# A change to a kernel

A Trainium2 kernel in Tile. Each change is traced through the code before it is run; then its result is given, and at the end why.

## The inputs

From the reference program:

~~~python
kernel_name = 'mk_adaln_ffn_d1_seqx_r2_b56b73'
~~~

The reference program's inputs, by name, type and shape:

~~~text
x: float32 [16, 512, 512]
fside_Bx1x1024x16_0: float32 [16, 1, 512, 16]
cond_1024: float32 [16, 512]
L0_cond_W: float32 [512, 512]
L0_cond_fc_bias: float32 [512]
L0_ffn_w_router: float32 [512, 16]
L0_ffn_b_router: float32 [16]
L0_ffn_w1: float32 [2048, 512]
L0_ffn_b1: float32 [2048]
L0_ffn_w2: float32 [512, 2048]
L0_ffn_b2: float32 [512]
~~~

## The kernel

This version passes the check below.

~~~python
from contextlib import ExitStack
import concourse.bass as bass
import concourse.tile as tile
from concourse import mybir
from concourse.masks import make_identity
from concourse._compat import with_exitstack
F32 = mybir.dt.float32
BF16 = mybir.dt.bfloat16
I32 = mybir.dt.int32
U32 = mybir.dt.uint32
AF = mybir.ActivationFunctionType
ALU = mybir.AluOpType
AX = mybir.AxisListType
PSUM = bass.MemoryType.PSUM
DRAM = bass.MemoryType.DRAM
P = 128
TOP_K = 4
T = 128
LOG_T = 7
@with_exitstack
def adaln_ffn_kernel(
    ctx: ExitStack,
    tc: tile.TileContext,
    x: bass.AP,
    fside: bass.AP,
    cond: bass.AP,
    cond_wT: bass.AP,
    fc_bias: bass.AP,
    w_router: bass.AP,
    b_router: bass.AP,
    w1T: bass.AP,
    b1: bass.AP,
    w2T: bass.AP,
    b2: bass.AP,
    out: bass.AP,
):
    nc = tc.nc
    B, S, D = x.shape
    R = fside.shape[3]
    E = w_router.shape[1]
    H = w1T.shape[1]
    NC = S // P
    ND = D // P
    PB = S * TOP_K // T
    KEPT = 2
    WW = ND * P + 4 + D
    Q = 4
    CE = NC * E
    N = B * S
    NSLOT = E * N
    AHEAD = 22
    NT = B * PB + E - 1
    NTC = -(-(NT - AHEAD) // P)
    assert H == E * P and S == NC * P and D == ND * P and T == 1 << LOG_T and ND == NC == 4
    assert B % Q == 0 and B > 2 * Q and AHEAD <= min(P, Q * PB - (E - 1))
    x_v = x.rearrange("b (p c) d -> b p c d", c=NC)
    out_v = out.rearrange("b (p c) d -> b p c d", c=NC)
    const = ctx.enter_context(tc.tile_pool(name="const", bufs=1))
    dram = ctx.enter_context(tc.tile_pool(name="dram", bufs=1, space=DRAM))
    ps_t = ctx.enter_context(tc.tile_pool(name="ps_t", bufs=2, space=PSUM))
    ps_w = ctx.enter_context(tc.tile_pool(name="ps_w", bufs=2, space=PSUM))
    ps_m = ctx.enter_context(tc.tile_pool(name="ps_m", bufs=2, space=PSUM))
    ps_s = ctx.enter_context(tc.tile_pool(name="ps_s", bufs=2, space=PSUM))
    g_d = dram.tile([NSLOT, D], I32, name="g_d")
    y_d = dram.tile([NSLOT, D], I32, name="y_d")
    SYNC = mybir.DependencyInfo(mybir.DependencyClass.Sync, mybir.DependencyReason.DATA)
    def alone(ins):
        tc.declare_no_dep(ins.ins, group="put_g", reason="disjoint rows of the lists")
        tc.declare_no_dep(ins.ins, group="get_g", reason="the tiles that run ahead are full")
        tc.add_to_no_dep_group("put_g", ins.ins)
    small = ctx.enter_context(tc.tile_pool(name="small", bufs=2))
    vp = ctx.enter_context(tc.tile_pool(name="vp", bufs=2))
    gtp = ctx.enter_context(tc.tile_pool(name="gtp", bufs=5))
    xp = ctx.enter_context(tc.tile_pool(name="xp", bufs=KEPT))
    to_put = ExitStack()
    one = to_put.enter_context(tc.tile_pool(name="one", bufs=1, side="right"))
    gp = to_put.enter_context(tc.tile_pool(name="gp", bufs=2, side="right"))
    st1 = ExitStack()
    up = st1.enter_context(tc.tile_pool(name="up", bufs=1))
    wp = st1.enter_context(tc.tile_pool(name="wp", bufs=2))
    xs, vs = {}, {}
    def load(b):
        vs[b] = vp.tile([P, ND, R], F32, tag="v", name=f"v_{b}")
        nc.sync.dma_start(out=vs[b], in_=fside[b, 0].rearrange("(k p) r -> p k r", p=P))
        xs[b] = xp.tile([P, NC, D], F32, tag="x", name=f"x_{b}")
        nc.sync.dma_start(out=xs[b], in_=x_v[b])
    load(0)
    wc = const.tile([P, ND, D], F32, name="wc")
    nc.scalar.dma_start(out=wc, in_=cond_wT.rearrange("(k p) o -> p k o", p=P))
    fc_n = const.tile([ND, P], F32, name="fc_n")
    nc.gpsimd.dma_start(out=fc_n, in_=fc_bias.rearrange("(k p) -> k p", p=P))
    cond_n = const.tile([B, D], F32, name="cond_n")
    nc.gpsimd.dma_start(out=cond_n, in_=cond)
    wr = const.tile([P, ND, E], F32, name="wr")
    nc.gpsimd.dma_start(out=wr, in_=w_router.rearrange("(k p) e -> p k e", p=P))
    br = const.tile([P, E], F32, name="br")
    nc.gpsimd.dma_start(out=br, in_=b_router.partition_broadcast(P))
    b1_n = const.tile([E, P], F32, name="b1_n")
    nc.gpsimd.dma_start(out=b1_n, in_=b1.rearrange("(e p) -> e p", p=P))
    b2_b = const.tile([P, D], F32, name="b2_b")
    nc.gpsimd.dma_start(out=b2_b, in_=b2.partition_broadcast(P))
    if B > 1:
        load(1)
    wall = const.tile([P, E, WW], F32, name="wall")
    nc.gpsimd.memset(wall[:, :, ND * P : ND * P + 4], 0.0)
    w1_v = w1T.rearrange("(k p) h -> p k h", p=P)
    w2_v = w2T.rearrange("(e p) d -> p e d", p=P)
    def load_w(e):
        nc.sync.dma_start(
            out=wall[:, e, 0 : ND * P].rearrange("p (k j) -> p k j", j=P), in_=w1_v[:, :, e * P : (e + 1) * P]
        )
        nc.sync.dma_start(out=wall[:, e, ND * P + 4 : WW], in_=w2_v[:, e, :])
    ident = const.tile([P, P], F32, name="ident")
    make_identity(nc, ident)
    col_i = const.tile([P, P], I32, name="col_i")
    nc.gpsimd.iota(col_i, pattern=[[1, P]], base=0, channel_multiplier=0)
    row_i = const.tile([P, NTC], I32, name="row_i")
    nc.gpsimd.iota(row_i, pattern=[[P, NTC]], base=0, channel_multiplier=1)
    rest_i = const.tile([P, NTC], I32, name="rest_i")
    nc.gpsimd.iota(
        rest_i, pattern=[[-T * P, NTC]], base=NSLOT + (B * PB - AHEAD - 1) * T, channel_multiplier=-T
    )
    off_i = const.tile([P, E], I32, name="off_i")
    nc.gpsimd.iota(off_i, pattern=[[N, E]], base=0, channel_multiplier=0)
    col = const.tile([P, P], F32, name="col")
    nc.vector.tensor_copy(col, col_i)
    row = const.tile([P, NTC], F32, name="row")
    nc.vector.tensor_copy(row, row_i)
    upper = const.tile([P, P], BF16, name="upper")
    nc.vector.tensor_scalar(upper, col, row[:, 0:1], None, ALU.is_gt)
    ones = const.tile([P, P], BF16, name="ones")
    nc.vector.memset(ones, 1.0)
    ZB = 4
    zero = const.tile([P, ZB * D], F32, name="zero")
    nc.gpsimd.memset(zero, 0.0)
    def clear(i):
        nc.sync.dma_start(out=g_d[NSLOT - i * T : NSLOT - (i - 1) * T, :], in_=zero[:, 0:D].bitcast(I32))
    off = const.tile([P, E], F32, name="off")
    nc.vector.tensor_copy(off, off_i)
    free = const.tile([P, E], F32, name="free")
    nc.vector.tensor_copy(free, off_i)
    cum = const.tile([P, 1 + B * CE], F32, name="cum")
    nc.vector.memset(cum[:, 0:1], 0.0)
    first_q = const.tile([P, B * CE], F32, name="first_q")
    full = const.tile([P, E], F32, name="full")
    left = const.tile([P, E], F32, name="left")
    begun_by = const.tile([P, E], F32, name="begun_by")
    nc.vector.memset(begun_by, 0.0)
    row_t = [const.tile([P, 1], I32, name="row_a"), const.tile([P, NTC], I32, name="row_b")]
    blk_t = [const.tile([P, 1], I32, name="blk_a"), const.tile([P, NTC], I32, name="blk_b")]
    pt = ps_t.tile([P, 512], F32, tag="t", name="pt_fc")
    nc.tensor.transpose(pt[:, :ND], fc_n, ident[:ND, :ND])
    fcT = const.tile([P, ND], F32, name="fcT")
    nc.vector.tensor_copy(fcT, pt[:, :ND])
    pt = ps_t.tile([P, 512], F32, tag="t", name="pt_cond")
    for k in range(ND):
        nc.tensor.transpose(pt[:, k * B : (k + 1) * B], cond_n[:, k * P : (k + 1) * P], ident[:B, :B])
    biasT = const.tile([P, ND, B], F32, name="biasT")
    nc.vector.tensor_tensor(
        biasT,
        pt[:, : ND * B].rearrange("p (k b) -> p k b", b=B),
        fcT.unsqueeze(2).to_broadcast([P, ND, B]),
        ALU.add,
    )
    pt = ps_t.tile([P, 512], F32, tag="t", name="pt_b1")
    nc.tensor.transpose(pt[:, :E], b1_n, ident[:E, :E])
    nc.vector.tensor_copy(wall[:, :, ND * P], pt[:, :E])
    wes, xTs, gTs, grs, ohs, pres = {}, {}, {}, {}, {}, {}
    slot = const.tile([P, B, NC, TOP_K], I32, name="slot")
    uTs, uss, pls, pus = {}, {}, {}, {}
    RG = P // ND
    v4 = const.tile([P, ND, ND, RG], F32, name="v4")
    nc.gpsimd.memset(v4, 0.0)
    def spread_v(b):
        nc.scalar.copy(v4[:, :, :, 0:R], vs[b].unsqueeze(2).to_broadcast([P, ND, ND, R]))
    def turn_v(b):
        pu = ps_s.tile([P, ND, P], F32, tag="s", name=f"pu_{b}")
        for k in range(ND):
            nc.tensor.transpose(pu[:, k, :], v4[:, k].rearrange("p i r -> p (i r)"), ident)
        pus[b] = pu
    def weights(b):
        wes[b] = wp.tile([P, ND, D], F32, tag="we", name=f"we_{b}")
        pws = []
        for k in range(ND):
            pool, tag = ((ps_t, "t"), (ps_w, "w"))[k // 2]
            pws.append(pool.tile([P, D], F32, tag=tag, name=f"pw_{b}_{k}"))
            at = slice(k * RG, k * RG + R)
            nc.tensor.matmul(pws[k], lhsT=uTs[b][at, k * P : (k + 1) * P], rhs=uss[b][at, :], start=True, stop=True)
        for k in range(ND):
            nc.vector.tensor_tensor(wes[b][:, k, :], pws[k], wc[:, k, :], ALU.add)
    def turn_x(b, k):
        pt = ps_t.tile([P, NC, P], F32, tag="t", name=f"ptx_{b}_{k}")
        for c in range(NC):
            nc.tensor.transpose(pt[:, c, :], xs[b][:, c, k * P : (k + 1) * P], ident)
        t = wp.tile([P, S], F32, tag=f"xT{k}", name=f"xT_{b}_{k}")
        nc.vector.tensor_copy(t, pt.rearrange("p c t -> p (c t)"))
        xTs[b, k] = t
    pms = {}
    def cond_half(b, h):
        o = h // 2
        if h % 2 == 0:
            pms[o] = ps_m.tile([P, S], F32, tag="m", name=f"pc_{b}_{o}")
        for k in range(h % 2 * ND // 2, (h % 2 + 1) * ND // 2):
            ins = nc.tensor.matmul(
                pms[o], lhsT=wes[b][:, k, o * P : (o + 1) * P], rhs=xTs[b, k], start=(k == 0), stop=(k == ND - 1)
            )
        if h % 2:
            gelu(b, o, pms[o])
        return ins
    def gelu(b, o, pm):
        gTs[b, o] = gp.tile([P, S], F32, tag=f"g{o}", name=f"gT_{b}_{o}")
        nc.scalar.activation(gTs[b, o], pm, AF.Gelu, bias=biasT[:, o, b : b + 1])
    CG = P // ND
    wr_g = const.tile([P, ND, CG], F32, name="wr_g")
    nc.gpsimd.memset(wr_g, 0.0)
    nc.vector.tensor_copy(wr_g[:, :, 0:E], wr)
    pick4 = const.tile([P, E], F32, name="pick4")
    nc.vector.tensor_reduce(pick4, ident.rearrange("p (k e) -> p e k", e=CG)[:, 0:E, :], AX.X, ALU.add)
    parts = {}
    def logits_in(b):
        pa = ps_s.tile([P, S], F32, tag="s", name=f"pa_{b}")
        for k in range(ND):
            nc.tensor.matmul(
                pa[k * CG : (k + 1) * CG, :], lhsT=wr_g[:, k, :], rhs=gTs[b, k], start=True, stop=True,
            )
        parts[b] = one.tile([P, S], F32, tag="parts", name=f"parts_{b}")
        nc.scalar.copy(parts[b], pa)
    def logits(b):
        pls[b] = ps_s.tile([P, NC, E], F32, tag="s", name=f"pl_{b}")
        for c in range(NC):
            nc.tensor.matmul(pls[b][:, c, :], lhsT=parts[b][:, c * P : (c + 1) * P], rhs=pick4, start=True, stop=True)
    prs, exs = {}, {}
    def route_in(b):
        pr = one.tile([P, NC, E], F32, tag="pr", name=f"pr_{b}")
        nc.vector.tensor_tensor(pr, pls[b], br.unsqueeze(1).to_broadcast([P, NC, E]), ALU.add)
        mx = small.tile([P, NC], F32, tag="mx", name=f"mx_{b}")
        nc.vector.tensor_reduce(mx, pr, AX.X, ALU.max)
        nc.vector.tensor_tensor(pr, pr, mx.unsqueeze(2).to_broadcast([P, NC, E]), ALU.subtract)
        exs[b] = small.tile([P, NC, E], F32, tag="ex", name=f"ex_{b}")
        nc.scalar.activation(exs[b], pr, AF.Exp)
    def route(b):
        route_a(b)
        route_b(b)
        route_c(b)
    tis = {}
    def route_a(b):
        ex = exs[b]
        sm = small.tile([P, NC], F32, tag="sm", name=f"sm_{b}")
        nc.vector.tensor_reduce(sm, ex, AX.X, ALU.add)
        rs = small.tile([P, NC], F32, tag="rs", name=f"rs_{b}")
        nc.vector.reciprocal(rs, sm)
        nc.vector.tensor_tensor(ex, ex, rs.unsqueeze(2).to_broadcast([P, NC, E]), ALU.mult)
        top = small.tile([P, NC, 8], F32, tag="top", name=f"top_{b}")
        ti = tis[b] = small.tile([P, NC, 8], U32, tag="ti", name=f"ti_{b}")
        for c in range(NC):
            nc.vector.max(top[:, c, :], ex[:, c, :])
            nc.vector.max_index(ti[:, c, :], top[:, c, :], ex[:, c, :])
    def route_b(b):
        ti = tis[b]
        tf = small.tile([P, NC, TOP_K], F32, tag="tf", name=f"tf_{b}")
        nc.vector.tensor_copy(tf, ti[:, :, 0:TOP_K])
        oh = one.tile([P, NC, TOP_K, E], F32, tag="oh", name=f"oh_{b}")
        nc.vector.tensor_tensor(
            oh,
            tf.unsqueeze(3).to_broadcast([P, NC, TOP_K, E]),
            col[:, None, None, 0:E].to_broadcast([P, NC, TOP_K, E]),
            ALU.is_equal,
        )
        ohs[b] = oh
    def route_c(b):
        oh = ohs[b]
        mask = small.tile([P, NC, E], BF16, tag="mask", name=f"mask_{b}")
        with nc.allow_low_precision("counts of up to 4"):
            nc.vector.tensor_reduce(mask, oh.rearrange("p c j e -> p c e j"), AX.X, ALU.add)
        acc = small.tile([P, NC + 1, E], BF16, tag="acc", name=f"acc_{b}")
        nc.vector.memset(acc[:, 0, :], 0.0)
        for c in range(NC):
            nc.vector.tensor_tensor(acc[:, c + 1, :], acc[:, c, :], mask[:, c, :], ALU.add)
        ohs[b] = (oh, mask, acc)
    def turn_g(b, c):
        grs[b, c] = gp.tile([P, D], F32, tag=f"gr{c}", name=f"gr_{b}_{c}")
        pt = ps_t.tile([P, ND, P], F32, tag="t", name=f"ptg_{b}_{c}")
        for k in range(ND):
            nc.tensor.transpose(pt[:, k, :], gTs[b, k][:, c * P : (c + 1) * P], ident)
        if c % 2:
            nc.vector.tensor_copy(grs[b, c], pt.rearrange("p k f -> p (k f)"))
        else:
            nc.scalar.copy(grs[b, c], pt.rearrange("p k f -> p (k f)"))
    def count(q, ahead=False):
        n, at = Q * NC, Q * q * CE
        base = off if ahead else left
        v = first_q[:, at : at + n * E]
        w = v.rearrange("p (k e) -> p k e", e=E)
        nc.vector.tensor_tensor(
            w, lens[q].rearrange("p b c e -> p (b c) e"), base.unsqueeze(1).to_broadcast([P, n, E]), ALU.subtract
        )
        if ahead:
            nc.vector.tensor_tensor(w, w, full.unsqueeze(1).to_broadcast([P, n, E]), ALU.min)
        num = one.tile([P, n * E], I32, tag="num", name=f"num_{q}_{ahead}")
        nc.vector.tensor_scalar(num, v, float(T - 1), 0.0, ALU.add, ALU.max)
        nc.vector.tensor_scalar(num, num, LOG_T, None, ALU.logical_shift_right)
        has = one.tile([P, (n + 1) * E], F32, tag="has", name=f"has_{q}_{ahead}")
        nc.vector.tensor_copy(has[:, 0:E], begun_by)
        nc.vector.tensor_copy(has[:, E:], num)
        if not ahead:
            nc.vector.tensor_copy(begun_by, has[:, n * E :])
        nc.vector.tensor_tensor(v, has[:, E:], has[:, 0 : n * E], ALU.subtract)
        nc.vector.tensor_tensor_scan(
            cum[:, 1 + at : 1 + at + n * E], v, v, cum[:, at : at + 1], ALU.add, ALU.bypass
        )
        nc.vector.tensor_tensor(v, has[:, 0 : n * E], cum[:, at : at + n * E], ALU.subtract)
        nc.vector.tensor_scalar(v, v, float(T), None, ALU.mult)
        nc.vector.tensor_tensor(w, w, base.unsqueeze(1).to_broadcast([P, n, E]), ALU.add)
    def fill():
        fl = small.tile([P, E], F32, tag="fl", name="fl")
        nc.vector.tensor_tensor(fl, lens[0][:, Q - 1, NC - 1, :], off, ALU.subtract)
        fl_i = small.tile([P, E], I32, tag="fl_i", name="fl_i")
        nc.vector.tensor_copy(fl_i, fl)
        nc.vector.tensor_scalar(fl_i, fl_i, LOG_T, None, ALU.logical_shift_right)
        nc.vector.tensor_scalar(full, fl_i, float(T), None, ALU.mult)
    def take():
        n = Q * CE
        m = one.tile([P, (Q * NC + 1) * E], F32, tag="has", name="taken")
        nc.vector.tensor_scalar(m[:, 0 : n + 1], cum[:, 0 : n + 1], float(AHEAD), None, ALU.min)
        d = one.tile([P, Q * CE], F32, tag="own", name="taken_each")[:, 0:n]
        nc.vector.tensor_tensor(d, m[:, 1 : n + 1], m[:, 0:n], ALU.subtract)
        t = small.tile([P, E], F32, tag="fl", name="taken_list")
        nc.vector.tensor_reduce(t, d.rearrange("p (k e) -> p e k", e=E), AX.X, ALU.add)
        nc.vector.tensor_scalar(t, t, float(T), None, ALU.mult)
        nc.vector.tensor_tensor(left, off, t, ALU.add)
    pps, lens = {}, {}
    def rank(b):
        _, mask, acc = ohs[b]
        pp = pps[b] = ps_s.tile([P, 2 * NC + 1, E], F32, tag="s", name=f"pp_{b}")
        nc.tensor.matmul(
            pp[:, 0 : NC + 1, :].rearrange("p c e -> p (c e)"), lhsT=ones, rhs=acc.rearrange("p c e -> p (c e)"),
            start=True, stop=True,
        )
        inner = pp[:, NC + 1 :, :].rearrange("p c e -> p (c e)")
        nc.tensor.matmul(inner, lhsT=upper, rhs=mask.rearrange("p c e -> p (c e)"), start=True, stop=False)
        nc.tensor.matmul(
            inner, lhsT=ones, rhs=acc[:, 0:NC, :].rearrange("p c e -> p (c e)"), start=False, stop=True
        )
    def place(b):
        oh, pp = ohs[b][0], pps[b]
        at = free.unsqueeze(1).to_broadcast([P, NC, E])
        pos = one.tile([P, NC, E], F32, tag="pos", name=f"pos_{b}")
        nc.vector.tensor_tensor(pos, pp[:, NC + 1 :, :], at, ALU.add)
        q, i = divmod(b, Q)
        if i == 0:
            lens[q] = small.tile([P, Q, NC, E], F32, tag="len", name=f"len_{q}")
        nc.vector.tensor_tensor(lens[q][:, i], pp[:, 1 : NC + 1, :], at, ALU.add)
        nc.vector.tensor_copy(free, lens[q][:, i, NC - 1, :])
        nc.vector.tensor_tensor(oh, oh, pos.unsqueeze(2).to_broadcast([P, NC, TOP_K, E]), ALU.mult)
        sf = small.tile([P, NC, TOP_K], F32, tag="sf", name=f"sf_{b}")
        nc.vector.tensor_reduce(sf, oh, AX.X, ALU.add)
        nc.vector.tensor_copy(slot[:, b], sf)
    early = []
    def put(b, c, j, after):
        ins = nc.gpsimd.indirect_dma_start(
            out=g_d[:, :],
            out_offset=bass.IndirectOffsetOnAxis(ap=slot[:, b, c, j : j + 1], axis=0),
            in_=grs[b, c].bitcast(I32),
            in_offset=None,
        )
        tc.add_manual_dep(ins.ins, after.ins.name, SYNC, reason="spread over the products")
        alone(ins)
        if b < Q:
            early.append(ins.ins)
    ZL = P // E
    NZ = T // ZB // ZL
    pick_l = const.tile([P, E], F32, name="pick_l")
    nc.vector.tensor_reduce(pick_l, ident.rearrange("p (k e) -> p e k", e=E), AX.X, ALU.add)
    part_i = const.tile([P, NZ], I32, name="part_i")
    nc.gpsimd.iota(part_i, pattern=[[P, NZ]], base=0, channel_multiplier=1)
    nc.vector.tensor_scalar(part_i, part_i, E.bit_length() - 1, None, ALU.logical_shift_right)
    part = const.tile([P, NZ], F32, name="part")
    nc.vector.tensor_copy(part, part_i)
    zero_i = const.tile([P, 1 + NZ], I32, name="zero_i")
    def ends():
        both = one.tile([P, 2, E], F32, tag="both", name="both")
        nc.vector.tensor_scalar(both[:, 1, :], begun_by, float(T), None, ALU.mult)
        nc.vector.tensor_tensor(both[:, 1, :], both[:, 1, :], left, ALU.add)
        nc.vector.tensor_copy(both[:, 0, :], free)
        nc.vector.tensor_tensor(both, both, pick_l.unsqueeze(1).to_broadcast([P, 2, E]), ALU.mult)
        end = one.tile([P, 2], F32, tag="end", name="end")
        nc.vector.tensor_reduce(end, both, AX.X, ALU.add)
        up_i = small.tile([P, 1], I32, tag="up_i", name="up_i")
        nc.vector.tensor_scalar(up_i, end[:, 0:1], float(ZB - 1), None, ALU.add)
        nc.vector.tensor_scalar(up_i, up_i, ZB.bit_length() - 1, None, ALU.logical_shift_right)
        lim = small.tile([P, 2], F32, tag="lim", name="lim")
        nc.vector.tensor_scalar(lim[:, 0:1], up_i, float(ZB), None, ALU.mult)
        nc.vector.tensor_scalar(lim[:, 1:2], end[:, 1:2], 1.0 / ZB, None, ALU.mult)
        at = one.tile([P, 1 + NZ], F32, tag="at", name="at")
        nc.vector.tensor_scalar(at[:, 0:1], part[:, 0:1], end[:, 0:1], None, ALU.add)
        first_b = small.tile([P, 1], F32, tag="first_b", name="first_b")
        nc.vector.tensor_copy(first_b, up_i)
        nc.vector.tensor_scalar(at[:, 1:], part, first_b, None, ALU.add)
        skip = one.tile([P, 1 + NZ], F32, tag="skip", name="skip")
        nc.vector.tensor_scalar(skip[:, 0:1], at[:, 0:1], lim[:, 0:1], float(2 * NSLOT), ALU.is_ge, ALU.mult)
        nc.vector.tensor_scalar(skip[:, 1:], at[:, 1:], lim[:, 1:2], float(2 * NSLOT), ALU.is_ge, ALU.mult)
        nc.vector.tensor_tensor(at, at, skip, ALU.add)
        nc.vector.tensor_copy(zero_i, at)
    g_blocks = g_d.rearrange("(n r) d -> n (r d)", r=ZB)
    def put_zero(i, after):
        ins = nc.gpsimd.indirect_dma_start(
            out=g_blocks if i else g_d[:, :],
            out_offset=bass.IndirectOffsetOnAxis(ap=zero_i[:, i : i + 1], axis=0),
            in_=(zero if i else zero[:, 0:D]).bitcast(I32),
            in_offset=None,
            bounds_check=NSLOT // ZB - 1 if i else NSLOT - 1,
            oob_is_err=False,
        )
        tc.add_manual_dep(ins.ins, after.ins.name, SYNC, reason="spread over the products")
        alone(ins)
    tabs = {}
    def table_part(t, i, h, n):
        NP, m = (B if t else Q) * CE // n, NTC if t else 1
        if i == h == 0:
            tabs[t] = [small.tile([P, m, n], F32, tag=f"{k}{t}", name=f"{k}{t}") for k in ("rowf", "blk")]
        rowf, blk = tabs[t]
        at = h * NP
        le = one.tile([P, Q * CE], F32, tag="le", name=f"le_{t}_{i}_{h}")[:, 0:NP]
        own = one.tile([P, Q * CE], F32, tag="own", name=f"own_{t}_{i}_{h}")[:, 0:NP]
        nc.vector.tensor_scalar(le, cum[:, at : at + NP], row[:, i : i + 1], None, ALU.is_le)
        nc.vector.scalar_tensor_tensor(own, cum[:, at + 1 : at + 1 + NP], row[:, i : i + 1], le, ALU.is_gt, ALU.mult)
        nc.vector.tensor_tensor(
            le.rearrange("p (b e) -> p b e", e=E), own.rearrange("p (b e) -> p b e", e=E),
            col[:, None, 0:E].to_broadcast([P, NP // E, E]), ALU.mult,
        )
        nc.vector.tensor_reduce(blk[:, i, h : h + 1], le, AX.X, ALU.add)
        nc.vector.tensor_tensor(own, own, first_q[:, at : at + NP], ALU.mult)
        nc.vector.tensor_reduce(rowf[:, i, h : h + 1], own, AX.X, ALU.add)
    def table(t):
        n = NTC if t else 1
        row_s = small.tile([P, n], F32, tag=f"row_s{t}", name=f"row_s{t}")
        nc.vector.tensor_reduce(row_s, tabs[t][0], AX.X, ALU.add)
        blk_s = small.tile([P, n], F32, tag=f"blk_s{t}", name=f"blk_s{t}")
        nc.vector.tensor_reduce(blk_s, tabs[t][1], AX.X, ALU.add)
        step = small.tile([P, n], F32, tag=f"step{t}", name=f"step{t}")
        nc.vector.tensor_scalar(step, row[:, 0:n], float(T), None, ALU.mult)
        nc.vector.tensor_tensor(row_s, row_s, step, ALU.add)
        if t:
            last = small.tile([P, n], F32, tag="last", name="last")
            nc.vector.tensor_scalar(last, row[:, 0:n], cum[:, B * CE :], None, ALU.is_ge)
            rest = small.tile([P, n], F32, tag="rest", name="rest")
            nc.vector.tensor_copy(rest, rest_i)
            nc.vector.tensor_tensor(rest, rest, step, ALU.subtract)
            nc.vector.tensor_tensor(rest, rest, last, ALU.mult)
            nc.vector.tensor_tensor(row_s, row_s, rest, ALU.add)
            nc.vector.tensor_scalar(last, last, float(E - 1), None, ALU.mult)
            nc.vector.tensor_tensor(blk_s, blk_s, last, ALU.add)
        nc.vector.tensor_copy(row_t[t], row_s)
        nc.vector.tensor_scalar(blk_s, blk_s, float(WW), None, ALU.mult)
        nc.vector.tensor_copy(blk_t[t], blk_s)
    def table_ahead():
        table_part(0, 0, 0, 1)
        table(0)
    def turn_v_out(b):
        pu = pus[b].rearrange("r k p -> r (k p)")
        uTs[b] = up.tile([P, D], F32, tag="uT", name=f"uT_{b}")
        nc.vector.tensor_copy(uTs[b], pu)
        uss[b] = up.tile([P, D], F32, tag="us", name=f"us_{b}")
        nc.scalar.mul(uss[b], pu, 1.0 / (D * R))
    later = [(clear, i) for i in range(1, E)] + [(load_w, e) for e in range(E)]
    chores = {Q + 1: [(fill,), (count, 0, True)], Q + 2: [(take,), (table_ahead,)]}
    for q in range(B // Q - 1):
        chores.setdefault(Q * q + Q + (3 if q == 0 else 1), []).append((count, q))
    parts_of = [(table_part, 1, i, h, B // Q) for h in range(B // Q) for i in range(NTC)]
    known = NTC * (B // Q - 1)
    for k in range(known):
        chores.setdefault(B - 2 + k // 3, []).append(parts_of[k])
    def window(b):
        a = b - 1
        do = [[] for _ in range(2 * ND)]
        if b + 1 < B:
            do[0] += [(weights, b + 1)]
            do[2] += [(turn_x, b + 1, 0), (turn_x, b + 1, 1)]
            do[4] += [(turn_x, b + 1, 2), (turn_x, b + 1, 3)]
            if b > 0:
                do[1] += [(logits_in, a)]
                do[3] += [(logits, a), (route_in, a)]
                do[4] += [(route, a)]
                do[5] += [(turn_g, a, 0), (turn_g, a, 1)]
                do[6] += [(turn_g, a, 2), (turn_g, a, 3)]
                do[7] += [(rank, a), (place, a)]
            if b + 2 < B:
                do[2] += [(spread_v, b + 2)]
                do[5] += [(turn_v, b + 2), (turn_v_out, b + 2)]
        else:
            do[0] += [(logits_in, a)]
            do[1] += [(logits, a), (route_in, a)]
            do[2] += [(turn_g, a, 0), (turn_g, a, 1), (route, a)]
            do[3] += [(turn_g, a, 2), (turn_g, a, 3)]
            do[5] += [(rank, a), (place, a)]
        for h, what in zip((1, 3, 6), chores.get(b, ())):
            do[h] += [what]
        for h in range(2 * ND):
            ins = cond_half(b, h)
            for what, *args in do[h]:
                what(*args)
            if b > 1:
                for j in (0, 1):
                    put(b - 2, h // 2, h % 2 * 2 + j, ins)
            if later:
                what, *args = later.pop(0)
                what(*args)
    wall_f = wall.rearrange("p e w -> p (e w)")
    WHY = "worked out from the lists' lengths, which add up to TOP_K slots for each token"
    rows, gts, wcs, gss, hTs, mark, stores = {}, {}, {}, {}, {}, {}, []
    def tile_of(i):
        t = i >= AHEAD
        i -= AHEAD * t
        return t, (slice(i % P, i % P + 1), slice(i // P, i // P + 1))
    def fetch(i):
        t, at = tile_of(i)
        rows[i] = nc.values_load(
            row_t[t][at], engines=[mybir.EngineType.SP], min_val=0, max_val=NSLOT - T,
            skip_runtime_bounds_check_because=WHY,
        )
        gts[i] = gtp.tile([P, D], F32, tag="gt", name=f"gt_{i}")
        ins = nc.sync.dma_start(out=gts[i].bitcast(I32), in_=g_d[bass.DynSlice(rows[i], T), :])
        if not t:
            tc.declare_no_dep(ins.ins, group="put_g", keep=early, reason="a full tile has no slot of later elements")
            tc.add_to_no_dep_group("get_g", ins.ins)
    def pick(i):
        t, at = tile_of(i)
        w = nc.values_load(
            blk_t[t][at], engines=[mybir.EngineType.DVE], min_val=0, max_val=(E - 1) * WW,
            skip_runtime_bounds_check_because=WHY,
        )
        wcs[i] = wcp.tile([P, WW], F32, tag="wcur", name=f"wcur_{i}")
        nc.vector.tensor_copy(wcs[i], wall_f[:, bass.DynSlice(w, WW)])
    def turn(i):
        gs = gsp.tile([P, ND, T], F32, tag="gs", name=f"gs_{i}")
        pt = ps_t.tile([P, ND, T], F32, tag="t", name=f"pts_{i}")
        for k in range(ND):
            nc.tensor.transpose(pt[:, k, :], gts[i][:, k * P : (k + 1) * P], ident)
        nc.scalar.copy(gs.rearrange("p k t -> p (k t)"), pt.rearrange("p k t -> p (k t)"))
        gss[i] = gs
    def first(i):
        ph = ps_s.tile([P, T], F32, tag="s", name=f"ph_{i}")
        for k in range(ND):
            mark[0] = nc.tensor.matmul(
                ph, lhsT=wcs[i][:, k * P : (k + 1) * P], rhs=gss[i][:, k, :], start=(k == 0), stop=(k == ND - 1)
            )
        h = hp.tile([P, T], F32, tag="h", name=f"h_{i}")
        nc.scalar.activation(h, ph, AF.Relu, bias=wcs[i][:, ND * P : ND * P + 1])
        hTs[i] = h
    def second(i):
        y = yp.tile([P, D], F32, tag="y", name=f"y_{i}")
        py = ps_m.tile([P, D], F32, tag="m", name=f"py_{i}")
        nc.tensor.matmul(py, lhsT=hTs[i], rhs=wcs[i][:, ND * P + 4 : WW], start=True, stop=True)
        nc.scalar.copy(y, py)
        ins = nc.sync.dma_start(out=y_d[bass.DynSlice(rows[i], T), :], in_=y.bitcast(I32))
        tc.declare_no_dep(ins.ins, group="put_y", reason="tiles have slots of their own")
        tc.declare_no_dep(ins.ins, group="get_y", reason="the slots that were read belong to earlier tiles")
        tc.add_to_no_dep_group("put_y", ins.ins)
        stores.append(ins.ins)
    xrs, ygs = {}, {}
    def begun(b, c):
        n = b * NC + c + 1
        return max(AHEAD + E, n * PB // NC + E - 1)
    def load_x(b, c):
        if b >= B - KEPT:
            xrs[b, c] = xs[b][:, c, :]
            return
        k = (b * NC + c) % (XA + XB)
        pool, tag = (xap, "xa") if k < XA else (xbp, "xb")
        xrs[b, c] = pool.tile([P, D], F32, tag=tag, name=f"xr_{b}_{c}")
        nc.scalar.dma_start(out=xrs[b, c], in_=x_v[b][:, c, :])
    def get_y(b, c, j):
        if j % 2 == 0:
            ygs[b, c, j // 2] = ygp.tile([P, 2, D], F32, tag="yg", name=f"yg_{b}_{c}_{j}")
        ins = nc.gpsimd.indirect_dma_start(
            out=ygs[b, c, j // 2][:, j % 2, :].bitcast(I32),
            out_offset=None,
            in_=y_d[:, :],
            in_offset=bass.IndirectOffsetOnAxis(ap=slot[:, b, c, j : j + 1], axis=0),
        )
        new = stores[begun(b, c - 1) if b + c > 0 else 0 : begun(b, c)]
        tc.declare_no_dep(ins.ins, group="put_y", keep=new, reason="later tiles have no slot of this chunk")
        for p in new:
            tc.add_manual_dep(ins.ins, p.name, SYNC, reason="its rows")
        tc.keep_in_program_order(ins)
        tc.add_to_no_dep_group("get_y", ins.ins)
    def sum_b(b, c):
        nc.vector.tensor_tensor(xrs[b, c], xrs[b, c], b2_b, ALU.add)
    def sum_y(b, c, h):
        yg = ygs[b, c, h]
        nc.vector.tensor_tensor(yg[:, 0, :], yg[:, 0, :], yg[:, 1, :], ALU.add)
    def sum_x(b, c, h):
        nc.vector.tensor_tensor(xrs[b, c], xrs[b, c], ygs[b, c, h][:, 0, :], ALU.add)
    def store(b, c):
        nc.sync.dma_start(out=out_v[b][:, c, :], in_=xrs[b, c])
    work = {}
    GAP = 3
    XA, XB = 3, 8
    FREE = AHEAD - 4
    LAND = 3
    def plan(step, *what):
        work.setdefault(step, []).append(what)
    for b in range(B):
        for c in range(NC):
            at = max(begun(b, c) + GAP, at + TOP_K if b + c else 0)
            k = b * NC + c
            soon = FREE - 2 * XA + 2 * k if k < XA else FREE + 4 + k - XA
            plan(soon if k < XA + XB else max(at - 24, soon), load_x, b, c)
            for j in range(TOP_K):
                plan(at + j, get_y, b, c, j)
            plan(at + LAND, sum_b, b, c)
            for h in range(2):
                plan(at + LAND + 1 + 2 * h, sum_y, b, c, h)
                plan(at + LAND + 2 + 2 * h, sum_x, b, c, h)
            plan(at + LAND + 4, store, b, c)
    z = B - 1
    for step, *what in (
        (-1, logits_in, z), (0, logits, z), (0, route_in, z), (1, turn_g, z, 0), (1, turn_g, z, 1), (1, route_a, z),
        (2, route_b, z), (2, turn_g, z, 2), (3, route_c, z), (3, turn_g, z, 3), (4, rank, z), (5, place, z),
        (6, count, B // Q - 1), (7, ends), *((8 + k, *w) for k, w in enumerate(parts_of[known:])), (8 + NTC, table, 1),
    ):
        plan(step, *what)
    for i in range(NC * TOP_K):
        for k, b in enumerate((z - 1, z)):
            plan(8 * k + i // 2, lambda b, c, j: put(b, c, j, mark[0]), b, i // TOP_K, i % TOP_K)
    for i in range(1 + NZ):
        plan(16 + i // 3, lambda i: put_zero(i, mark[0]), i)
    ENG = mybir.EngineType
    with tc.manual_schedule(engines={ENG.PE, ENG.DVE, ENG.Activation}):
        spread_v(0)
        turn_v(0)
        turn_v_out(0)
        spread_v(1)
        for k in range(ND):
            turn_x(0, k)
            if k == 1:
                weights(0)
        turn_v(1)
        turn_v_out(1)
        for b in range(B):
            if 2 <= b + 2 < B:
                load(b + 2)
            window(b)
        st1.close()
        st2 = ExitStack()
        gsp = st2.enter_context(tc.tile_pool(name="gsp", bufs=2))
        wcp = st2.enter_context(tc.tile_pool(name="wcp", bufs=3))
        hp = st2.enter_context(tc.tile_pool(name="hp", bufs=2))
        yp = st2.enter_context(tc.tile_pool(name="yp", bufs=5))
        xap = st2.enter_context(tc.tile_pool(name="xap", bufs=XA))
        pick(0)
        for i in range(-4, max(work) + 1):
            if i == FREE:
                to_put.close()
                xbp = st2.enter_context(tc.tile_pool(name="xbp", bufs=XB, side="right"))
                ygp = st2.enter_context(tc.tile_pool(name="ygp", bufs=6, side="right"))
            if i + 4 < NT:
                fetch(i + 4)
            if 0 <= i + 1 < NT:
                turn(i + 1)
            if 0 <= i < NT:
                first(i)
            if 1 <= i <= NT:
                second(i - 1)
            if 1 <= i + 2 < NT:
                pick(i + 2)
            for what, *args in work.get(i, ()):
                what(*args)
        st2.close()
_OUTS = [((16, 512, 512), "float32")]
def kernel(
    x,
    fside_Bx1x1024x16_0,
    cond_1024,
    L0_cond_W,
    L0_cond_fc_bias,
    L0_ffn_w_router,
    L0_ffn_b_router,
    L0_ffn_w1,
    L0_ffn_b1,
    L0_ffn_w2,
    L0_ffn_b2,
):
    import numpy as _np
    import concourse.bacc as _bacc
    import concourse.tile as _tile
    from concourse import mybir as _mybir
    from concourse.bass_utils import run_bass_kernel_spmd as _run
    ins = {
        "x": x,
        "fside": fside_Bx1x1024x16_0,
        "cond": cond_1024,
        "cond_wT": _np.asarray(L0_cond_W).T,
        "fc_bias": L0_cond_fc_bias,
        "w_router": L0_ffn_w_router,
        "b_router": L0_ffn_b_router,
        "w1T": _np.asarray(L0_ffn_w1).T,
        "b1": L0_ffn_b1,
        "w2T": _np.asarray(L0_ffn_w2).T,
        "b2": L0_ffn_b2,
    }
    nc = _bacc.Bacc("TRN2", target_bir_lowering=False, num_devices=1)
    arrays, args = {}, []
    for name, value in ins.items():
        a = _np.ascontiguousarray(value)
        arrays[f"in_{name}_dram"] = a
        args.append(nc.dram_tensor(f"in_{name}_dram", a.shape, _mybir.dt.from_np(a.dtype), kind="ExternalInput").ap())
    for i, (shape, dtype) in enumerate(_OUTS):
        dt = _mybir.dt.from_np(_np.dtype(dtype))
        args.append(nc.dram_tensor(f"out_{i}_dram", shape, dt, kind="ExternalOutput").ap())
    with _tile.TileContext(nc) as tc:
        adaln_ffn_kernel(tc, *args)
    r = _run(nc, [arrays], core_ids=[0])
    return r.results[0]["out_0_dram"]
~~~

## The check

Each version is built for the chip and then run in the instruction-level simulator with its race detector on. The run must end, and the outputs must be finite and agree with the reference within bounds. A version can fail by a data race, a semaphore race, a deadlock, NaN or inf, wrong values, a read of memory that it has not written, or a refusal by the build. The simulator fills memory that was never written with NaN and refuses most reads of bytes that still belong to an earlier tile. Tile gives a tile its slot at its first write; tiles of one tag take their slots in the order in which the code first writes them, while other ready work may be reordered; a deadlock over slots is found when the kernel is built. The race detector takes semaphore waits and drains, with what follows from them, as order. Queue order serves between TensorE's matmuls and transposes, except in the row-tile case below; on another engine it does not order a compute instruction's write after an earlier compute instruction's read, whatever the distance. It also counts as data races, when nothing orders them, two engines on one PSUM bank and 32-partition quadrant, reads included; two matmuls from different row tiles of one tiling mode into one bank and quadrant; and two Pool instructions in which different Q7 cores both read or both write the same 16 partitions, the cores being counted from each operand's start partition. A wait on an engine's compute instruction covers its earlier compute instructions. Most reads of SBUF or PSUM bytes last written under another tensor's name are refused, padding included.

## Change 1, to the kernel above

~~~diff
--- before.py
+++ after.py
@@ -623,8 +623,6 @@
     for i in range(NC * TOP_K):
         for k, b in enumerate((z - 1, z)):
             plan(8 * k + i // 2, lambda b, c, j: put(b, c, j, mark[0]), b, i // TOP_K, i % TOP_K)
-    for i in range(1 + NZ):
-        plan(16 + i // 3, lambda i: put_zero(i, mark[0]), i)
     ENG = mybir.EngineType
     with tc.manual_schedule(engines={ENG.PE, ENG.DVE, ENG.Activation}):
         spread_v(0)
~~~

### Trace

1. The diff has one hunk. It removes the loop `for i in range(1 + NZ): plan(16 + i // 3, lambda i: put_zero(i, mark[0]), i)`. That drops the only calls of `put_zero`, which are indirect DMAs from `zero` into rows of `g_d` at indices from `zero_i`. No tile, tag, PSUM bank or shape changes. `ends`, `zero_i` and `put_zero` remain defined, and `ends` is still planned at step 7.

2. Sizes come first. The output shape gives B=16, S=512, D=512, so NC=ND=4, N=8192, PB=512*4/128=16 and NT=256+E-1. E is the router's width, which the input list gives as 16. `g_d` has E lists of 8192 rows, and list e starts at e*8192 (`off_i` steps by N).

3. Who writes `g_d` now? `put` writes rows `slot[:, b, c, j]`, one per token and choice, so list e is filled without holes from `off[e]` to `free[e]-1`. `clear(i)`, for i from 1 to E-1, writes rows NSLOT-i*128 up to NSLOT-(i-1)*128, which is the last (E-1)*128 rows of the last list. No other write of `g_d` is left.

4. Who reads it? `fetch(i)` reads 128 consecutive rows, `g_d[bass.DynSlice(rows[i], T), :]`. For i below AHEAD=22 the tiles are full: `fill` floors each list's length to a multiple of 128 in `full`, and `count(0, True)` takes the minimum with it. Tile 0 therefore reads only put rows, and so does tile 21.

5. From tile 22 the starts come from `row_b`. `count` without `ahead` uses `num = (len - left + 127) >> 7`, a ceiling, so the last tile of a list covers a remainder. Example: a list of 4000 rows has 31 full tiles (3968) and a last one with 32 filled rows, so rows 4000 to 4095 of that list are read as well. Could `clear` cover them? Its rows lie at the end of the last list's 8192-row range, far from a list end at 4000. It serves tiles past the last real one, whose start is computed from `rest_i`: NSLOT+(B*PB-AHEAD-1)*T minus 128 per tile.

6. Could all lists be multiples of 128? The total is 16*512*4=32768 slots, but each list's length depends on routing of the drawn inputs. NT has E-1 tiles beyond 256 exactly for remainders. Multiples in every list would be a coincidence. The removed writes covered from `free[e]` to the tile end: index 0 single rows up to a multiple of ZB=4, and the others blocks of 4 rows up to `end`. So rows up to that end are now never written, and per the check they hold NaN.

7. Does the read itself trip? The DMA moves I32 to I32 into `gts[i].bitcast(I32)`, and a copy of integers carries the bit pattern on. `gts[i]` is wholly written by that DMA, so SBUF coverage is intact.

8. Where does it reach arithmetic? `turn(i)` runs `nc.tensor.transpose(pt[:, k, :], gts[i][:, k * P : (k + 1) * P], ident)` on F32. The Trainium skill's page on TensorE gives it as `out = in.T @ identity`, the tokens being the contracted partitions. If evaluated as products, 0*NaN is NaN and every column of the tile is spoiled, including real tokens, whose `y` rows `get_y` then fetches into the output. If the transpose only moves data, NaN columns still enter `gs`, the matmul into `ph`, the Relu, `second` and `y_d`. Their y rows belong to no slot, so in that reading the output could stay clean while NaN arises on the way.

9. Does removal disturb order? `put_zero` used `alone` and a manual dependency on `mark[0]`. Remaining puts end at step 8+7=15, before `to_put.close()` at FREE=18, where `fetch(22)` is also issued. Those late fetches do not declare themselves independent of `put_g`, so they still follow the puts. `zero_i` being written and unread is harmless, and `zero` still serves `clear`. No slot depended on the removed DMAs.

10. Weighing: the build and the synchronisation look unaffected. The fault, on any schedule, is the tails of partial tiles in the lists, never written and so NaN. It first meets F32 arithmetic at `turn`, making NaN the expected first sign. A refusal as an unwritten read is second, since memory is stated to be filled rather than guarded.

Verdict before the run: it produces NaN or inf (chance of passing: 5 in 100).

### Result

The version read memory that it had not written, or went out of bounds.

~~~text
RuntimeError: Attempt to read data for DRAM tensor g_d_72 accessed memory that's partially uninitialized
~~~

## Trying a fix

Steps 5 and 6 found it: the refused tensor `g_d_72` is `g_d`, and "partially uninitialized" fits a 128-row `fetch` over the unfilled end of a list. List ends depend on routing, so one cure without `put_zero` is to zero every list beforehand.

~~~diff
--- before.py
+++ after.py
@@ -134,6 +134,9 @@
     zero = const.tile([P, ZB * D], F32, name="zero")
     nc.gpsimd.memset(zero, 0.0)
+    NCL = N // (ZB * P)
     def clear(i):
-        nc.sync.dma_start(out=g_d[NSLOT - i * T : NSLOT - (i - 1) * T, :], in_=zero[:, 0:D].bitcast(I32))
+        for e in range(E):
+            at = (e * NCL + i) * P
+            nc.sync.dma_start(out=g_blocks[at : at + P, :], in_=zero.bitcast(I32))
     off = const.tile([P, E], F32, name="off")
     nc.vector.tensor_copy(off, off_i)
@@ -463,5 +466,5 @@
         uss[b] = up.tile([P, D], F32, tag="us", name=f"us_{b}")
         nc.scalar.mul(uss[b], pu, 1.0 / (D * R))
-    later = [(clear, i) for i in range(1, E)] + [(load_w, e) for e in range(E)]
+    later = [(clear, i) for i in range(NCL)] + [(load_w, e) for e in range(E)]
     chores = {Q + 1: [(fill,), (count, 0, True)], Q + 2: [(take,), (table_ahead,)]}
     for q in range(B // Q - 1):
~~~

N=8192, ZB=4 and P=128 give 16 clears per list, issued in the 16 half-steps of windows 0 and 1, ahead of the first `put` in window 2. Clears are outside `put_g`, so puts and fetches still wait for them. No tile is added. The risk is an order lost between a clear and a later put on the same row, now that they really overlap, and 16*E large transfers to simulate. Passing looks likely. Chance of passing: 80 in 100.

The patched version passed the check.

The run confirms that zeroing all lists before the first put ends the refusal; the patched version was not run on a chip. It cures the fault and still drops the late `put_zero` calls. It gives up writing only the tails: every row of `g_d` is zeroed, because the places of the tails are not known so early, and `load_w` starts after 16 half-steps. `ends` and `zero_i` now serve nothing.

## Why change 1 failed

The rule is the check's: a version can fail by a read of memory that it has not written, in DRAM too. Before the change, `put_zero` wrote the rows from a list's end to the end of its last tile, so all 128 rows of a fetch had been written.

A chip would read whatever DRAM held there. Tail `y_d` rows belong to no slot; whether a NaN leftover would spread through the transposes to real tokens was not run.

The trace in hindsight. The verdict on passing was right, but the forecast outcome was not: NaN was expected and the unwritten read was refused. Steps 3 to 6 decided the cause, and the run of the patched version bears them out.

Step 10 is false in "making NaN the expected first sign" and in "memory is stated to be filled rather than guarded". The check lists "a read of memory that it has not written" as a failure of its own, and the refusal fell on the read of `g_d`, before any arithmetic on those rows. Step 7 asked about the read but tested only the dtype and the destination.

The result settles that a DRAM read is guarded. How the transpose treats NaN stays open. The patched version does not meet that question, because its clears leave zeros in the tails.

To carry over. When a change removes writes that pad a buffer, check every read with a fixed extent, such as 128 rows from a rounded-up tile count, against the rows still written; under this check the read itself can be refused before NaN can spread.
